# Recurrent cell recast with the batch on the product's partitions: plain fp32 matmuls, gating in gathered layout, gated product transposed back, gate tables in two parts

A Trainium2 kernel in raw Bass, reviewed for correctness before it was run.

## The reference

~~~python
import numpy as np
import jax
import jax.numpy as jnp
def _softmax(x, axis=-1):
    return jax.nn.softmax(x, axis=axis)
def _gelu(x):
    return jax.nn.gelu(x, approximate=True)
def _silu(x):
    return jax.nn.silu(x)
def _sigmoid(x):
    return jax.nn.sigmoid(x)
def _layernorm(x, axis=-1, eps=1e-05):
    m = jnp.mean(x, axis=axis, keepdims=True)
    v = jnp.var(x, axis=axis, keepdims=True)
    return (x - m) / jnp.sqrt(v + eps)
def _scatter_add(tgt, idx, src, axis=0):
    return tgt.at[idx].add(src)
def _segment_sum(src, seg, n):
    return jax.ops.segment_sum(src, seg, n)
kernel_name = 'mk_rec_standalone_d1_rec_r8_3430cf'
def setup_inputs(seed: int=0):
    np.random.seed(seed)
    _w = jnp.asarray
    def _rec_inputs():
        import jax
        import jax.numpy as jnp
        _rk = jax.random.key(seed)
        r_state = -0.000928989 + 1.00043 * jax.random.normal(jax.random.fold_in(_rk, 1), (1024, 256), jnp.float32)
        r_token = jax.random.randint(jax.random.fold_in(_rk, 2), (1024,), 49, 31986, jnp.int32)
        return (r_state, r_token)
    r_state, r_token = _rec_inputs()
    def _L0_rec_setup():
        import jax, jax.numpy as jnp
        import numpy as np
        VOCAB = 4000
        HIDDEN = 256
        NLAYERS = 6
        BATCH = 512
        key = jax.random.key(seed)
        k1, k2, k3, k4 = jax.random.split(key, 4)
        state = jax.random.normal(k1, (BATCH, HIDDEN), dtype=jnp.float32)
        token = jax.random.randint(k2, (BATCH,), 0, VOCAB, dtype=jnp.int32)
        ih = jax.random.normal(k3, (NLAYERS, VOCAB, HIDDEN), dtype=jnp.float32) * 0.02
        hh = jax.random.normal(k4, (NLAYERS, HIDDEN, HIDDEN), dtype=jnp.float32) * 0.02
        return {'state': state, 'token': token, 'ih': ih, 'hh': hh}
    _L0_rec_all = _L0_rec_setup()
    _L0_rec_in = {k: v for k, v in _L0_rec_all.items() if k in ('ih', 'hh')}
    del _L0_rec_all
    return {'r_state': r_state, 'r_token': r_token, 'L0_rec_ih': _L0_rec_in['ih'], 'L0_rec_hh': _L0_rec_in['hh']}
def reference(r_state, r_token, L0_rec_ih, L0_rec_hh):
    import jax
    import jax.numpy as jnp
    def _L0_rec_ref(state, token, ih, hh):
        import jax, jax.numpy as jnp
        import numpy as np
        VOCAB = 4000
        HIDDEN = 256
        NLAYERS = 6
        BATCH = 512
        n_layers = ih.shape[0]
        for i in range(n_layers):
            gate = ih[i][token]
            state = jnp.tanh(state + jnp.matmul(state, hh[i]) * gate)
        return state
    y = _L0_rec_ref(r_state, r_token, L0_rec_ih, L0_rec_hh)
    return y
_drawn_inputs = setup_inputs
def setup_inputs(seed=0):
    import zlib
    import numpy as np
    out = dict(_drawn_inputs(seed))
    spreads = {}
    factors = {'L0_rec_ih': 3.854, 'L0_rec_hh': 3.835}
    for name, (base, spread) in spreads.items():
        noise = np.random.default_rng([zlib.crc32(name.encode()), seed]).standard_normal(out[name].shape)
        drawn = base * np.exp(spread * noise) if base else spread * noise
        out[name] = jnp.asarray(drawn.astype(out[name].dtype))
    for name, factor in factors.items():
        out[name] = (out[name] * factor).astype(out[name].dtype)
    return out
~~~

## The kernel before

This version passed the check below.

~~~python
import concourse.bass as bass
from concourse import mybir
from contextlib import ExitStack
P = 128
BATCH = 1024
HIDDEN = 256
LAYERS = 6
VOCAB = 4000
KC = HIDDEN // P
QUARTERS = 4
LAST_QUARTER = QUARTERS - 1
QB = BATCH // QUARTERS
TILES = BATCH // P
TPQ = TILES // QUARTERS
PART_LAYERS = [2, 2, 2]
PARTS = len(PART_LAYERS)
FIRST_LAYER = [sum(PART_LAYERS[:h]) for h in range(PARTS)]
STEPS = LAYERS * QUARTERS
LAST_LAYER = STEPS - QUARTERS
GATE_BANKS = 4
WARM_UP = 18
TURN_ORDER = [0, 1, 2, 4, 3, 5, 6, 7] + list(range(8, STEPS))
TURN_OF = {n: k for k, n in enumerate(TURN_ORDER)}
WEIGHTS_AFTER = {1: (0, 0), 2: (0, 5), 3: (1, 0), 4: (1, 2), 5: (1, 4)}
POOL_LOW_STATE = [5, 7, 9, 11, 13, 15, 17, 19]
POOL_LOW_WEIGHTS = [1, 2]
def recurrent_cells(nc, state_t, token, gate_rows, hh, out_t):
    f32, f32r = mybir.dt.float32, mybir.dt.float32r
    i32, u32 = mybir.dt.int32, mybir.dt.uint32
    ALU, ACT = mybir.AluOpType, mybir.ActivationFunctionType
    state_v = state_t.rearrange("(c p) (q b) -> q p c b", p=P, q=QUARTERS)
    out_v = out_t.rearrange("(c p) (q b) -> q p c b", p=P, q=QUARTERS)
    w_v = hh.rearrange("l (c p) n -> l p c n", p=P)
    with ExitStack() as ctx:
        def sb(name, shape, dt):
            return ctx.enter_context(nc.sbuf_tensor(name, shape, dt))
        def sem(name):
            return ctx.enter_context(nc.semaphore(name))
        tok = sb("tok", [P, TILES], i32)
        tok_held = sb("tok_held", [P, TILES], f32)
        wrap = sb("wrap", [P, TILES], f32)
        row_of = sb("row_of", [P, TILES], i32)
        gate = [sb(f"gate{h}", [P, TILES, PART_LAYERS[h] * HIDDEN], f32) for h in range(PARTS)]
        gate_t = sb("gate_t", [P, STEPS, KC, QB], f32)
        w = sb("w", [P, LAYERS, KC, HIDDEN], f32)
        wh = sb("wh", [P, LAYERS, KC, HIDDEN], f32r)
        wl = sb("wl", [P, LAYERS, KC, HIDDEN], f32r)
        s = sb("s", [P, QUARTERS, KC, QB], f32)
        sh = sb("sh", [P, QUARTERS, KC, QB], f32r)
        sl = sb("sl", [P, QUARTERS, KC, QB], f32r)
        pre = sb("pre", [P, QUARTERS, KC, QB], f32)
        ident = sb("ident", [P, P], f32)
        prod = [ctx.enter_context(nc.psum_tensor(f"prod{q}", [P, KC, QB], f32)) for q in range(QUARTERS)]
        turned = [ctx.enter_context(nc.psum_tensor(f"turned{b}", [P, KC, QB], f32)) for b in range(GATE_BANKS)]
        last_prod = [prod[LAST_QUARTER], prod[0]]
        tok_in = sem("tok_in")
        state_in = [sem(f"state_in{q}") for q in range(QUARTERS)]
        w_in = [sem(f"w_in{l}") for l in range(LAYERS)]
        gate_in = [[sem(f"gate_in{h}_{t}") for t in range(TILES)] for h in range(PARTS)]
        ident_zero = sem("ident_zero")
        ident_ready = sem("ident_ready")
        index_step = sem("index_step")
        rows_ready = sem("rows_ready")
        wh_ready = sem("wh_ready")
        wl_dve = sem("wl_dve")
        wl_pool = sem("wl_pool")
        sh_ready = sem("sh_ready")
        sl_dve = sem("sl_dve")
        sl_pool = sem("sl_pool")
        gate_turned = sem("gate_turned")
        gate_ready = sem("gate_ready")
        prod_ready = sem("prod_ready")
        gated = sem("gated")
        pre_ready = sem("pre_ready")
        s_ready = sem("s_ready")
        out_done = sem("out_done")
        def wait_wl(eng, l):
            if l in POOL_LOW_WEIGHTS:
                eng.wait_ge(wl_pool, POOL_LOW_WEIGHTS.index(l) + 1)
            else:
                eng.wait_ge(wl_dve, sum(k not in POOL_LOW_WEIGHTS for k in range(l + 1)))
        def wait_sl(eng, n):
            made = n - QUARTERS
            if made in POOL_LOW_STATE:
                eng.wait_ge(sl_pool, POOL_LOW_STATE.index(made) + 1)
            else:
                eng.wait_ge(sl_dve, n + 1 - sum(k <= made for k in POOL_LOW_STATE))
        with nc.Block() as block:
            @block.sync
            def _(sp):
                def load_state(q):
                    sp.dma_start(s[:, q], state_v[q]).then_inc(state_in[q], 16)
                def load_weights(l):
                    sp.dma_start(w[:, l], w_v[l]).then_inc(w_in[l], 16)
                sp.dma_start(tok[:, :], token).then_inc(tok_in, 16)
                load_state(0)
                load_weights(0)
                load_state(1)
                load_state(2)
                sp.wait_ge(rows_ready, 1)
                load_state(3)
                for l in range(1, LAYERS):
                    h, t = WEIGHTS_AFTER[l]
                    sp.wait_ge(gate_in[h][t], 16)
                    load_weights(l)
                for q in range(QUARTERS - 1):
                    sp.wait_ge(s_ready, LAST_LAYER + q + 1)
                    sp.dma_start(out_v[q], s[:, q]).then_inc(out_done, 16)
                for m in range(KC):
                    sp.wait_ge(s_ready, STEPS + m)
                    sp.dma_start(out_v[LAST_QUARTER][:, m], s[:, LAST_QUARTER, m]).then_inc(out_done, 16)
                sp.wait_ge(out_done, 16 * (QUARTERS - 1 + KC))
            @block.gpsimd
            def _(pool):
                nc.gpsimd.memset(ident[:, :], 0.0).then_inc(ident_zero, 1)
                pool.wait_ge(ident_zero, 1)
                nc.gpsimd.affine_select(out=ident[:, :], in_=ident[:, :], compare_op=ALU.not_equal, fill=1.0,
                                        base=0, pattern=[[-1, P]], channel_multiplier=1).then_inc(ident_ready, 1)
                def gather(h, tiles):
                    for t in tiles:
                        nc.gpsimd.indirect_dma_start(
                            gate[h][:, t], None, gate_rows[h],
                            bass.IndirectOffsetOnAxis(row_of[:, t:t + 1].bitcast(u32), 0),
                        ).then_inc(gate_in[h][t], 16)
                def low_weights(l):
                    pool.wait_ge(w_in[l], 16)
                    pool.wait_ge(wh_ready, l + 1)
                    nc.gpsimd.tensor_tensor(wl[:, l], w[:, l], wh[:, l].bitcast(f32), ALU.subtract).then_inc(wl_pool, 1)
                pool.wait_ge(rows_ready, 1)
                gather(0, range(TILES))
                low_weights(1)
                gather(1, range(5))
                low_weights(2)
                gather(1, range(5, TILES))
                for i, n in enumerate(POOL_LOW_STATE):
                    q = n % QUARTERS
                    pool.wait_ge(s_ready, n + 1)
                    nc.gpsimd.tensor_tensor(sl[:, q], s[:, q], sh[:, q].bitcast(f32), ALU.subtract).then_inc(sl_pool, 1)
                    if i < QUARTERS:
                        gather(2, range(i * TPQ, (i + 1) * TPQ))
            @block.scalar
            def _(act):
                def round_weights(l):
                    act.wait_ge(w_in[l], 16)
                    nc.scalar.copy(wh[:, l], w[:, l]).then_inc(wh_ready, 1)
                def round_input(q):
                    act.wait_ge(state_in[q], 16)
                    nc.scalar.copy(sh[:, q], s[:, q]).then_inc(sh_ready, 1)
                def keep_gates(n):
                    k = TURN_OF[n]
                    act.wait_ge(gate_turned, k + 1)
                    nc.scalar.copy(gate_t[:, n], turned[k % GATE_BANKS][:, :, :]).then_inc(gate_ready, 1)
                def tanh(n):
                    q = n % QUARTERS
                    act.wait_ge(pre_ready, n + 1)
                    if n < LAST_LAYER:
                        nc.scalar.activation(sh[:, q], pre[:, q], ACT.Tanh).then_inc(sh_ready, 1)
                    nc.scalar.activation(s[:, q], pre[:, q], ACT.Tanh).then_inc(s_ready, 1)
                round_input(0)
                round_weights(0)
                for q in range(1, QUARTERS):
                    round_input(q)
                keep_gates(0)
                round_weights(1)
                keep_gates(1)
                tanh(0)
                keep_gates(2)
                keep_gates(4)
                keep_gates(3)
                tanh(1)
                tanh(2)
                round_weights(2)
                tanh(3)
                keep_gates(5)
                keep_gates(6)
                tanh(4)
                keep_gates(7)
                tanh(5)
                keep_gates(8)
                for n in range(6, STEPS - 1):
                    tanh(n)
                    if n + 3 < STEPS:
                        keep_gates(n + 3)
                    if n % QUARTERS == 2 and 3 <= n // QUARTERS + 2 < LAYERS:
                        round_weights(n // QUARTERS + 2)
                for m in range(KC):
                    act.wait_ge(pre_ready, STEPS + m)
                    nc.scalar.activation(s[:, LAST_QUARTER, m], pre[:, LAST_QUARTER, m], ACT.Tanh).then_inc(s_ready, 1)
            @block.vector
            def _(dve):
                dve.wait_ge(tok_in, 16)
                nc.vector.tensor_scalar(tok_held[:, :], tok[:, :], -float(VOCAB), float(VOCAB - 1), ALU.max, ALU.min).then_inc(index_step, 1)
                dve.wait_ge(index_step, 1)
                nc.vector.tensor_scalar(wrap[:, :], tok_held[:, :], 0.0, float(VOCAB), ALU.is_lt, ALU.mult).then_inc(index_step, 1)
                dve.wait_ge(index_step, 2)
                nc.vector.tensor_tensor(row_of[:, :], tok_held[:, :], wrap[:, :], ALU.add).then_inc(rows_ready, 1)
                def low_weights(l):
                    dve.wait_ge(w_in[l], 16)
                    dve.wait_ge(wh_ready, l + 1)
                    nc.vector.tensor_tensor(wl[:, l], w[:, l], wh[:, l].bitcast(f32), ALU.subtract).then_inc(wl_dve, 1)
                def low_state(q):
                    nc.vector.tensor_tensor(sl[:, q], s[:, q], sh[:, q].bitcast(f32), ALU.subtract).then_inc(sl_dve, 1)
                def low_input(q):
                    dve.wait_ge(state_in[q], 16)
                    dve.wait_ge(sh_ready, q + 1)
                    low_state(q)
                low_input(0)
                low_weights(0)
                for q in range(1, QUARTERS):
                    low_input(q)
                for n in range(STEPS - 1):
                    l, q = divmod(n, QUARTERS)
                    dve.wait_ge(prod_ready, n + 1)
                    dve.wait_ge(gate_ready, TURN_OF[n] + 1)
                    nc.vector.tensor_tensor(pre[:, q], prod[q][:, :, :], gate_t[:, n], ALU.mult).then_inc(gated, 1)
                    made = 0 if n == 1 else n - 2
                    if (n == 1 or n >= 3) and made < LAST_LAYER and made not in POOL_LOW_STATE:
                        dve.wait_ge(s_ready, made + 1)
                        low_state(made % QUARTERS)
                    dve.wait_ge(gated, n + 1)
                    nc.vector.tensor_tensor(pre[:, q], pre[:, q], s[:, q], ALU.add).then_inc(pre_ready, 1)
                    if q == 0 and 0 < l < LAYERS - 1 and l + 1 not in POOL_LOW_WEIGHTS:
                        low_weights(l + 1)
                q, n = LAST_QUARTER, STEPS - 1
                dve.wait_ge(gate_ready, STEPS)
                for m in range(KC):
                    dve.wait_ge(prod_ready, STEPS + m)
                    nc.vector.tensor_tensor(pre[:, q, m], last_prod[m][:, m], gate_t[:, n, m], ALU.mult).then_inc(gated, 1)
                for m in range(KC):
                    dve.wait_ge(gated, STEPS + m)
                    nc.vector.tensor_tensor(pre[:, q, m], pre[:, q, m], s[:, q, m], ALU.add).then_inc(pre_ready, 1)
            @block.tensor
            def _(pe):
                def turn(k):
                    n = TURN_ORDER[k]
                    l, q = divmod(n, QUARTERS)
                    h = max(h for h in range(PARTS) if FIRST_LAYER[h] <= l)
                    if k >= GATE_BANKS:
                        pe.wait_ge(gate_ready, k - GATE_BANKS + 1)
                    for t in range(TPQ):
                        tile = q * TPQ + t
                        pe.wait_ge(gate_in[h][tile], 16)
                        for c in range(KC):
                            at = (l - FIRST_LAYER[h]) * HIDDEN + c * P
                            last = nc.tensor.transpose(turned[k % GATE_BANKS][:, c, t * P:(t + 1) * P],
                                                       gate[h][:, tile, at:at + P], ident[:, :])
                    last.then_inc(gate_turned, 1)
                def product(n):
                    l, q = divmod(n, QUARTERS)
                    pe.wait_ge(wh_ready, l + 1)
                    pe.wait_ge(sh_ready, n + 1)
                    for m in range(KC):
                        bank = prod[q] if n < STEPS - 1 else last_prod[m]
                        if n == STEPS - 1 and m == 1:
                            pe.wait_ge(gated, LAST_LAYER + 1)
                        passes = [(wh, sh), (wl, sh), (wh, sl)]
                        for i, (a, b) in enumerate(passes):
                            if m == 0 and i == 1:
                                wait_wl(pe, l)
                            if m == 0 and i == 2:
                                wait_sl(pe, n)
                            for c in range(KC):
                                last = nc.tensor.matmul(bank[:, m, :], a[:, l, c, m * P:(m + 1) * P], b[:, q, c, :],
                                                        start=(i == 0 and c == 0), stop=(i == 2 and c == KC - 1))
                        if m == KC - 1 or n == STEPS - 1:
                            last.then_inc(prod_ready, 1)
                pe.wait_ge(ident_ready, 1)
                for _ in range(WARM_UP):
                    nc.tensor.transpose(turned[0][:, 0, 0:P], ident[:, :], ident[:, :])
                product(0)
                product(1)
                turn(0)
                product(2)
                turn(1)
                product(3)
                turn(2)
                turn(3)
                turn(4)
                product(4)
                turn(5)
                turn(6)
                product(5)
                turn(7)
                product(6)
                turn(8)
                for n in range(7, STEPS):
                    product(n)
                    if n + 2 < STEPS:
                        turn(n + 2)
def kernel(r_state, r_token, L0_rec_ih, L0_rec_hh):
    import numpy as _np
    import concourse.bacc as _bacc
    from concourse import mybir as _mybir
    from concourse.bass_utils import run_bass_kernel_spmd as _run
    ih = _np.asarray(L0_rec_ih).transpose(1, 0, 2)
    arrays = {
        "state_t": _np.ascontiguousarray(_np.asarray(r_state).T),
        "token": _np.ascontiguousarray(_np.asarray(r_token).reshape(TILES, P).T),
        "hh": _np.ascontiguousarray(_np.asarray(L0_rec_hh)),
    }
    for h, l in enumerate(FIRST_LAYER):
        arrays[f"gates{h}"] = _np.ascontiguousarray(ih[:, l:l + PART_LAYERS[h]]).reshape(VOCAB, -1)
    nc = _bacc.Bacc("TRN2", target_bir_lowering=False, num_devices=1)
    dram = {n: nc.dram_tensor(f"{n}_dram", a.shape, _mybir.dt.from_np(a.dtype), kind="ExternalInput").ap() for n, a in arrays.items()}
    out_t = nc.dram_tensor("out_t_dram", (HIDDEN, BATCH), _mybir.dt.float32, kind="ExternalOutput").ap()
    recurrent_cells(nc, dram["state_t"], dram["token"], [dram[f"gates{h}"] for h in range(PARTS)], dram["hh"], out_t)
    r = _run(nc, [{f"{n}_dram": a for n, a in arrays.items()}], core_ids=[0])
    return _np.ascontiguousarray(r.results[0]["out_t_dram"].T)
~~~

## The change

The change computes each step's product with batch rows on the partitions, so gathered gate rows multiply it directly and no longer need transposing first. The gated product is then transposed back on TensorE and added to the hidden-major state before the tanh. Plain fp32 matmuls replace the three-pass f32r split, which removes the rounding copies and low parts from ScalarE, VectorE and GpSimd. The gate tables are gathered in two parts, and the last quarter finishes tile by tile using two banks for the products and two for the transposes.

~~~diff
--- before.py
+++ after.py
@@ -11,26 +11,22 @@
 LAST_QUARTER = QUARTERS - 1
 QB = BATCH // QUARTERS
 TILES = BATCH // P
 TPQ = TILES // QUARTERS
-PART_LAYERS = [2, 2, 2]
+PART_LAYERS = [2, 4]
 PARTS = len(PART_LAYERS)
 FIRST_LAYER = [sum(PART_LAYERS[:h]) for h in range(PARTS)]
 STEPS = LAYERS * QUARTERS
 LAST_LAYER = STEPS - QUARTERS
-GATE_BANKS = 4
 WARM_UP = 18
-TURN_ORDER = [0, 1, 2, 4, 3, 5, 6, 7] + list(range(8, STEPS))
-TURN_OF = {n: k for k, n in enumerate(TURN_ORDER)}
-WEIGHTS_AFTER = {1: (0, 0), 2: (0, 5), 3: (1, 0), 4: (1, 2), 5: (1, 4)}
-POOL_LOW_STATE = [5, 7, 9, 11, 13, 15, 17, 19]
-POOL_LOW_WEIGHTS = [1, 2]
+WEIGHTS_AFTER = {1: (0, 1), 2: (0, 5), 3: (1, 0), 4: (1, 2), 5: (1, 4)}
 def recurrent_cells(nc, state_t, token, gate_rows, hh, out_t):
-    f32, f32r = mybir.dt.float32, mybir.dt.float32r
+    f32 = mybir.dt.float32
     i32, u32 = mybir.dt.int32, mybir.dt.uint32
     ALU, ACT = mybir.AluOpType, mybir.ActivationFunctionType
     state_v = state_t.rearrange("(c p) (q b) -> q p c b", p=P, q=QUARTERS)
     out_v = out_t.rearrange("(c p) (q b) -> q p c b", p=P, q=QUARTERS)
+    out_tile = out_t.rearrange("(c p) (t b) -> t p c b", p=P, t=TILES)
     w_v = hh.rearrange("l (c p) n -> l p c n", p=P)
     with ExitStack() as ctx:
         def sb(name, shape, dt):
             return ctx.enter_context(nc.sbuf_tensor(name, shape, dt))
@@ -40,52 +36,31 @@
         tok_held = sb("tok_held", [P, TILES], f32)
         wrap = sb("wrap", [P, TILES], f32)
         row_of = sb("row_of", [P, TILES], i32)
         gate = [sb(f"gate{h}", [P, TILES, PART_LAYERS[h] * HIDDEN], f32) for h in range(PARTS)]
-        gate_t = sb("gate_t", [P, STEPS, KC, QB], f32)
         w = sb("w", [P, LAYERS, KC, HIDDEN], f32)
-        wh = sb("wh", [P, LAYERS, KC, HIDDEN], f32r)
-        wl = sb("wl", [P, LAYERS, KC, HIDDEN], f32r)
         s = sb("s", [P, QUARTERS, KC, QB], f32)
-        sh = sb("sh", [P, QUARTERS, KC, QB], f32r)
-        sl = sb("sl", [P, QUARTERS, KC, QB], f32r)
         pre = sb("pre", [P, QUARTERS, KC, QB], f32)
+        gp = sb("gp", [P, QUARTERS, TPQ, HIDDEN], f32)
         ident = sb("ident", [P, P], f32)
-        prod = [ctx.enter_context(nc.psum_tensor(f"prod{q}", [P, KC, QB], f32)) for q in range(QUARTERS)]
-        turned = [ctx.enter_context(nc.psum_tensor(f"turned{b}", [P, KC, QB], f32)) for b in range(GATE_BANKS)]
+        prod = [ctx.enter_context(nc.psum_tensor(f"prod{q}", [P, TPQ, HIDDEN], f32)) for q in range(QUARTERS)]
+        turned = [ctx.enter_context(nc.psum_tensor(f"turned{q}", [P, KC, QB], f32)) for q in range(QUARTERS)]
         last_prod = [prod[LAST_QUARTER], prod[0]]
+        last_turned = [turned[LAST_QUARTER], turned[0]]
         tok_in = sem("tok_in")
         state_in = [sem(f"state_in{q}") for q in range(QUARTERS)]
         w_in = [sem(f"w_in{l}") for l in range(LAYERS)]
         gate_in = [[sem(f"gate_in{h}_{t}") for t in range(TILES)] for h in range(PARTS)]
         ident_zero = sem("ident_zero")
         ident_ready = sem("ident_ready")
         index_step = sem("index_step")
         rows_ready = sem("rows_ready")
-        wh_ready = sem("wh_ready")
-        wl_dve = sem("wl_dve")
-        wl_pool = sem("wl_pool")
-        sh_ready = sem("sh_ready")
-        sl_dve = sem("sl_dve")
-        sl_pool = sem("sl_pool")
-        gate_turned = sem("gate_turned")
-        gate_ready = sem("gate_ready")
         prod_ready = sem("prod_ready")
         gated = sem("gated")
+        turn_ready = sem("turn_ready")
         pre_ready = sem("pre_ready")
         s_ready = sem("s_ready")
         out_done = sem("out_done")
-        def wait_wl(eng, l):
-            if l in POOL_LOW_WEIGHTS:
-                eng.wait_ge(wl_pool, POOL_LOW_WEIGHTS.index(l) + 1)
-            else:
-                eng.wait_ge(wl_dve, sum(k not in POOL_LOW_WEIGHTS for k in range(l + 1)))
-        def wait_sl(eng, n):
-            made = n - QUARTERS
-            if made in POOL_LOW_STATE:
-                eng.wait_ge(sl_pool, POOL_LOW_STATE.index(made) + 1)
-            else:
-                eng.wait_ge(sl_dve, n + 1 - sum(k <= made for k in POOL_LOW_STATE))
         with nc.Block() as block:
             @block.sync
             def _(sp):
                 def load_state(q):
@@ -105,189 +80,140 @@
                     load_weights(l)
                 for q in range(QUARTERS - 1):
                     sp.wait_ge(s_ready, LAST_LAYER + q + 1)
                     sp.dma_start(out_v[q], s[:, q]).then_inc(out_done, 16)
-                for m in range(KC):
-                    sp.wait_ge(s_ready, STEPS + m)
-                    sp.dma_start(out_v[LAST_QUARTER][:, m], s[:, LAST_QUARTER, m]).then_inc(out_done, 16)
-                sp.wait_ge(out_done, 16 * (QUARTERS - 1 + KC))
+                for t in range(TPQ):
+                    sp.wait_ge(s_ready, STEPS + t)
+                    sp.dma_start(out_tile[LAST_QUARTER * TPQ + t],
+                                 s[:, LAST_QUARTER, :, t * P:(t + 1) * P]).then_inc(out_done, 16)
+                sp.wait_ge(out_done, 16 * (QUARTERS - 1 + TPQ))
             @block.gpsimd
             def _(pool):
                 nc.gpsimd.memset(ident[:, :], 0.0).then_inc(ident_zero, 1)
                 pool.wait_ge(ident_zero, 1)
                 nc.gpsimd.affine_select(out=ident[:, :], in_=ident[:, :], compare_op=ALU.not_equal, fill=1.0,
                                         base=0, pattern=[[-1, P]], channel_multiplier=1).then_inc(ident_ready, 1)
-                def gather(h, tiles):
-                    for t in tiles:
-                        nc.gpsimd.indirect_dma_start(
-                            gate[h][:, t], None, gate_rows[h],
-                            bass.IndirectOffsetOnAxis(row_of[:, t:t + 1].bitcast(u32), 0),
-                        ).then_inc(gate_in[h][t], 16)
-                def low_weights(l):
-                    pool.wait_ge(w_in[l], 16)
-                    pool.wait_ge(wh_ready, l + 1)
-                    nc.gpsimd.tensor_tensor(wl[:, l], w[:, l], wh[:, l].bitcast(f32), ALU.subtract).then_inc(wl_pool, 1)
+                def gather(h, t):
+                    nc.gpsimd.indirect_dma_start(
+                        gate[h][:, t], None, gate_rows[h],
+                        bass.IndirectOffsetOnAxis(row_of[:, t:t + 1].bitcast(u32), 0),
+                    ).then_inc(gate_in[h][t], 16)
                 pool.wait_ge(rows_ready, 1)
-                gather(0, range(TILES))
-                low_weights(1)
-                gather(1, range(5))
-                low_weights(2)
-                gather(1, range(5, TILES))
-                for i, n in enumerate(POOL_LOW_STATE):
-                    q = n % QUARTERS
-                    pool.wait_ge(s_ready, n + 1)
-                    nc.gpsimd.tensor_tensor(sl[:, q], s[:, q], sh[:, q].bitcast(f32), ALU.subtract).then_inc(sl_pool, 1)
-                    if i < QUARTERS:
-                        gather(2, range(i * TPQ, (i + 1) * TPQ))
+                for t in range(TILES):
+                    gather(0, t)
+                for t in range(TILES):
+                    gather(1, t)
             @block.scalar
             def _(act):
-                def round_weights(l):
-                    act.wait_ge(w_in[l], 16)
-                    nc.scalar.copy(wh[:, l], w[:, l]).then_inc(wh_ready, 1)
-                def round_input(q):
-                    act.wait_ge(state_in[q], 16)
-                    nc.scalar.copy(sh[:, q], s[:, q]).then_inc(sh_ready, 1)
-                def keep_gates(n):
-                    k = TURN_OF[n]
-                    act.wait_ge(gate_turned, k + 1)
-                    nc.scalar.copy(gate_t[:, n], turned[k % GATE_BANKS][:, :, :]).then_inc(gate_ready, 1)
                 def tanh(n):
                     q = n % QUARTERS
                     act.wait_ge(pre_ready, n + 1)
-                    if n < LAST_LAYER:
-                        nc.scalar.activation(sh[:, q], pre[:, q], ACT.Tanh).then_inc(sh_ready, 1)
                     nc.scalar.activation(s[:, q], pre[:, q], ACT.Tanh).then_inc(s_ready, 1)
-                round_input(0)
-                round_weights(0)
-                for q in range(1, QUARTERS):
-                    round_input(q)
-                keep_gates(0)
-                round_weights(1)
-                keep_gates(1)
-                tanh(0)
-                keep_gates(2)
-                keep_gates(4)
-                keep_gates(3)
-                tanh(1)
-                tanh(2)
-                round_weights(2)
-                tanh(3)
-                keep_gates(5)
-                keep_gates(6)
-                tanh(4)
-                keep_gates(7)
-                tanh(5)
-                keep_gates(8)
-                for n in range(6, STEPS - 1):
+                for n in range(STEPS - 1):
                     tanh(n)
-                    if n + 3 < STEPS:
-                        keep_gates(n + 3)
-                    if n % QUARTERS == 2 and 3 <= n // QUARTERS + 2 < LAYERS:
-                        round_weights(n // QUARTERS + 2)
-                for m in range(KC):
-                    act.wait_ge(pre_ready, STEPS + m)
-                    nc.scalar.activation(s[:, LAST_QUARTER, m], pre[:, LAST_QUARTER, m], ACT.Tanh).then_inc(s_ready, 1)
+                q = LAST_QUARTER
+                for t in range(TPQ):
+                    act.wait_ge(pre_ready, STEPS + t)
+                    at = slice(t * P, (t + 1) * P)
+                    nc.scalar.activation(s[:, q, :, at], pre[:, q, :, at], ACT.Tanh).then_inc(s_ready, 1)
             @block.vector
             def _(dve):
                 dve.wait_ge(tok_in, 16)
                 nc.vector.tensor_scalar(tok_held[:, :], tok[:, :], -float(VOCAB), float(VOCAB - 1), ALU.max, ALU.min).then_inc(index_step, 1)
                 dve.wait_ge(index_step, 1)
                 nc.vector.tensor_scalar(wrap[:, :], tok_held[:, :], 0.0, float(VOCAB), ALU.is_lt, ALU.mult).then_inc(index_step, 1)
                 dve.wait_ge(index_step, 2)
                 nc.vector.tensor_tensor(row_of[:, :], tok_held[:, :], wrap[:, :], ALU.add).then_inc(rows_ready, 1)
-                def low_weights(l):
-                    dve.wait_ge(w_in[l], 16)
-                    dve.wait_ge(wh_ready, l + 1)
-                    nc.vector.tensor_tensor(wl[:, l], w[:, l], wh[:, l].bitcast(f32), ALU.subtract).then_inc(wl_dve, 1)
-                def low_state(q):
-                    nc.vector.tensor_tensor(sl[:, q], s[:, q], sh[:, q].bitcast(f32), ALU.subtract).then_inc(sl_dve, 1)
-                def low_input(q):
-                    dve.wait_ge(state_in[q], 16)
-                    dve.wait_ge(sh_ready, q + 1)
-                    low_state(q)
-                low_input(0)
-                low_weights(0)
-                for q in range(1, QUARTERS):
-                    low_input(q)
+                def gates_of(n, t):
+                    l, q = divmod(n, QUARTERS)
+                    h = max(h for h in range(PARTS) if FIRST_LAYER[h] <= l)
+                    at = (l - FIRST_LAYER[h]) * HIDDEN
+                    return h, gate[h][:, q * TPQ + t[0]:q * TPQ + t[-1] + 1, at:at + HIDDEN]
+                def gating(n):
+                    q = n % QUARTERS
+                    h, gates = gates_of(n, range(TPQ))
+                    dve.wait_ge(prod_ready, n + 1)
+                    for t in range(TPQ):
+                        dve.wait_ge(gate_in[h][q * TPQ + t], 16)
+                    nc.vector.tensor_tensor(gp[:, q], prod[q][:, :, :], gates, ALU.mult).then_inc(gated, 1)
+                def sum_up(n):
+                    q = n % QUARTERS
+                    dve.wait_ge(turn_ready, n + 1)
+                    nc.vector.tensor_tensor(pre[:, q], turned[q][:, :, :], s[:, q], ALU.add).then_inc(pre_ready, 1)
                 for n in range(STEPS - 1):
-                    l, q = divmod(n, QUARTERS)
-                    dve.wait_ge(prod_ready, n + 1)
-                    dve.wait_ge(gate_ready, TURN_OF[n] + 1)
-                    nc.vector.tensor_tensor(pre[:, q], prod[q][:, :, :], gate_t[:, n], ALU.mult).then_inc(gated, 1)
-                    made = 0 if n == 1 else n - 2
-                    if (n == 1 or n >= 3) and made < LAST_LAYER and made not in POOL_LOW_STATE:
-                        dve.wait_ge(s_ready, made + 1)
-                        low_state(made % QUARTERS)
-                    dve.wait_ge(gated, n + 1)
-                    nc.vector.tensor_tensor(pre[:, q], pre[:, q], s[:, q], ALU.add).then_inc(pre_ready, 1)
-                    if q == 0 and 0 < l < LAYERS - 1 and l + 1 not in POOL_LOW_WEIGHTS:
-                        low_weights(l + 1)
+                    gating(n)
+                    if n > 0:
+                        sum_up(n - 1)
                 q, n = LAST_QUARTER, STEPS - 1
-                dve.wait_ge(gate_ready, STEPS)
-                for m in range(KC):
-                    dve.wait_ge(prod_ready, STEPS + m)
-                    nc.vector.tensor_tensor(pre[:, q, m], last_prod[m][:, m], gate_t[:, n, m], ALU.mult).then_inc(gated, 1)
-                for m in range(KC):
-                    dve.wait_ge(gated, STEPS + m)
-                    nc.vector.tensor_tensor(pre[:, q, m], pre[:, q, m], s[:, q, m], ALU.add).then_inc(pre_ready, 1)
+                for t in range(TPQ):
+                    h, gates = gates_of(n, [t])
+                    dve.wait_ge(prod_ready, STEPS + t)
+                    nc.vector.tensor_tensor(gp[:, q, t:t + 1], last_prod[t][:, t:t + 1, :], gates, ALU.mult).then_inc(gated, 1)
+                    if t == 0:
+                        sum_up(n - 1)
+                for t in range(TPQ):
+                    at = slice(t * P, (t + 1) * P)
+                    dve.wait_ge(turn_ready, STEPS + t)
+                    nc.vector.tensor_tensor(pre[:, q, :, at], last_turned[t][:, :, at], s[:, q, :, at], ALU.add).then_inc(pre_ready, 1)
             @block.tensor
             def _(pe):
-                def turn(k):
-                    n = TURN_ORDER[k]
+                def multiply(n, tiles, banks):
                     l, q = divmod(n, QUARTERS)
-                    h = max(h for h in range(PARTS) if FIRST_LAYER[h] <= l)
-                    if k >= GATE_BANKS:
-                        pe.wait_ge(gate_ready, k - GATE_BANKS + 1)
-                    for t in range(TPQ):
-                        tile = q * TPQ + t
-                        pe.wait_ge(gate_in[h][tile], 16)
+                    for t in tiles:
                         for c in range(KC):
-                            at = (l - FIRST_LAYER[h]) * HIDDEN + c * P
-                            last = nc.tensor.transpose(turned[k % GATE_BANKS][:, c, t * P:(t + 1) * P],
-                                                       gate[h][:, tile, at:at + P], ident[:, :])
-                    last.then_inc(gate_turned, 1)
+                            last = nc.tensor.matmul(banks[t][:, t, :], s[:, q, c, t * P:(t + 1) * P], w[:, l, c, :],
+                                                    start=c == 0, stop=c == KC - 1)
+                    last.then_inc(prod_ready, 1)
+                def wait_state(n):
+                    if n < QUARTERS:
+                        pe.wait_ge(state_in[n], 16)
+                    else:
+                        pe.wait_ge(s_ready, n - QUARTERS + 1)
+                def turns(n, tiles, banks):
+                    q = n % QUARTERS
+                    for t in tiles:
+                        for c in range(KC):
+                            last = nc.tensor.transpose(banks[t][:, c, t * P:(t + 1) * P],
+                                                       gp[:, q, t, c * P:(c + 1) * P], ident[:, :])
+                    last.then_inc(turn_ready, 1)
+                def turn(n):
+                    pe.wait_ge(gated, n + 1)
+                    turns(n, range(TPQ), [turned[n % QUARTERS]] * TPQ)
                 def product(n):
                     l, q = divmod(n, QUARTERS)
-                    pe.wait_ge(wh_ready, l + 1)
-                    pe.wait_ge(sh_ready, n + 1)
-                    for m in range(KC):
-                        bank = prod[q] if n < STEPS - 1 else last_prod[m]
-                        if n == STEPS - 1 and m == 1:
-                            pe.wait_ge(gated, LAST_LAYER + 1)
-                        passes = [(wh, sh), (wl, sh), (wh, sl)]
-                        for i, (a, b) in enumerate(passes):
-                            if m == 0 and i == 1:
-                                wait_wl(pe, l)
-                            if m == 0 and i == 2:
-                                wait_sl(pe, n)
-                            for c in range(KC):
-                                last = nc.tensor.matmul(bank[:, m, :], a[:, l, c, m * P:(m + 1) * P], b[:, q, c, :],
-                                                        start=(i == 0 and c == 0), stop=(i == 2 and c == KC - 1))
-                        if m == KC - 1 or n == STEPS - 1:
-                            last.then_inc(prod_ready, 1)
+                    pe.wait_ge(w_in[l], 16)
+                    wait_state(n)
+                    multiply(n, range(TPQ), [prod[q]] * TPQ)
                 pe.wait_ge(ident_ready, 1)
                 for _ in range(WARM_UP):
                     nc.tensor.transpose(turned[0][:, 0, 0:P], ident[:, :], ident[:, :])
                 product(0)
                 product(1)
+                product(2)
+                product(3)
                 turn(0)
-                product(2)
                 turn(1)
-                product(3)
+                product(4)
                 turn(2)
+                product(5)
                 turn(3)
                 turn(4)
-                product(4)
-                turn(5)
-                turn(6)
-                product(5)
-                turn(7)
-                product(6)
-                turn(8)
-                for n in range(7, STEPS):
+                for n in range(6, STEPS - 1):
                     product(n)
-                    if n + 2 < STEPS:
-                        turn(n + 2)
+                    turn(n - 1)
+                n, q = STEPS - 1, LAST_QUARTER
+                wait_state(n)
+                for t in range(TPQ):
+                    if t == 1:
+                        pe.wait_ge(gated, LAST_LAYER + 1)
+                    multiply(n, [t], last_prod)
+                    if t == 0:
+                        turn(n - 1)
+                for t in range(TPQ):
+                    pe.wait_ge(gated, STEPS + t)
+                    if t == 1:
+                        pe.wait_ge(pre_ready, LAST_LAYER + 1)
+                    turns(n, [t], last_turned)
 def kernel(r_state, r_token, L0_rec_ih, L0_rec_hh):
     import numpy as _np
     import concourse.bacc as _bacc
     from concourse import mybir as _mybir
~~~

## The check

The check is the build for the chip, then a run in the instruction-level simulator with its race detector on. The run must end, and the outputs must be finite and agree with the reference within bounds. The ways it can end:

A. it passes
B. a data race: two accesses to the same memory (SBUF, PSUM or DRAM) that nothing orders, a PSUM bank conflict among them
C. a semaphore race: a wait that different increments can meet, or an increment or clear that is not ordered with a wait and can change what the wait sees
D. deadlock or hang: instructions wait on each other for ever, whether the build finds the cycle, the simulator stops, or the run times out
E. NaN or inf turns up in an output or on the way
F. wrong values: finite, but they differ from the reference by more than the check allows
G. a read of memory that was never written or still holds another tile's data, or an access out of bounds
H. the build refuses the kernel: no space, an operand or instruction that the hardware rules do not allow, or a check of the builder such as low-precision accumulation
I. the chip stops the program with an error

## The review, before the run

**Layout.** `s[:, q, c, t*P:(t+1)*P]` is stationary and `w[:, l, c, :]` is moving, so the product is [128 batch, 256 hidden], summed over `c`. Token tile `q*TPQ+t` puts the same batch rows on the same partitions, so `gates_of` matches. Its column base uses `FIRST_LAYER=[0,2]`, and the host slices are 512 and 1024 columns wide. The transposes return [hidden, c, batch], which is the layout of `s` and `pre`. `out_tile[6+t]` covers batch 768 onward. All shapes agree.

**Space.** SBUF needs about 85 KiB per partition. PSUM holds four `prod` and four `turned` tensors of 2 KiB each, exactly eight banks.

**Counts.** `prod_ready`, `gated`, `turn_ready`, `pre_ready` and `s_ready` each have a single incrementing engine. Each gets 23 increments from steps 0..22 and two from the last step, so waits on `STEPS + t` (24, 25) are met. TensorE issues products and turns in ascending order, so each count names its step. `out_done` reaches 80 from five DMAs, and the only wait is for the total.

**Reuse in steady state.**
- `prod[q]`: before product(n), an earlier turn has waited for at least `gated >= n-3`, so gating(n-4) has read the bank.
- `turned[q]`: before turn(n), TensorE has waited `s_ready >= n-3`. That follows tanh(n-4), and so sum_up(n-4).
- `gp[:, q]`: gating(n+4) needs product(n+4), which waits for tanh(n). tanh(n) follows turn(n).
- `pre[:, q]`: sum_up(n+4) lies behind the same chain through tanh(n).
- `s[:, q]`: tanh(n) follows sum_up(n), which follows product(n), so both readers are finished. For n<4 VectorE has no wait of its own on `state_in`, but TensorE's wait reaches it through `prod_ready`. The earlier kernel also relied on transitive ordering: Pool's read of `s` was ordered before the next tanh through TensorE and VectorE.

**Deadlock.** TensorE runs products 0–3, turn 0, turn 1, product 4, turn 2, product 5, turns 3 and 4, then product(n), turn(n-1). VectorE runs gating(n), sum_up(n-1). Product 4 needs sum_up(0), which needs turn 0, already issued. sum_up(3) needs turn 3, which is behind product 5, which needs only sum_up(1). In steady state product(n) needs sum_up(n-4), which VectorE reaches without product(n). GpSimd's gathers depend only on `rows_ready`, so the SP waits in `WEIGHTS_AFTER` are met.

**Last step.**
- Tile 0 goes into `prod[3]`, where gating(19) is finished. Tile 1 goes into `prod[0]` behind `pe.wait_ge(gated, LAST_LAYER + 1)`, which covers gating(20).
- The transposes use `turned[3]`, freed by `s_ready >= 20`, and `turned[0]`, freed by `pe.wait_ge(pre_ready, LAST_LAYER + 1)`.
- VectorE reads `turned[3]` while TensorE writes `turned[0]`, so the banks differ.
- `gate_in[1][6]` and `[7]` were already waited on in gating(11).

**Accumulation.** Tile 0's group is closed before tile 1's `start` clears the bank's bits. Only written columns are read. Warm-up transposes into `turned[0]` precede turn 0 on the same engine.

**Operand rules.** Each VectorE instruction has at most one PSUM input, GpSimd never touches PSUM, and all matmul and transpose operands are fp32.

**Numerics.** The gated product has a scale near 0.1 against a state near 1. fp32 throughout should be well within bounds.

**Least trusted place.** The last quarter is split by batch, so its halves interleave across `c`. ScalarE writes `s[:, 3, :, 0:128]` while VectorE may be reading `s[:, 3, :, 128:256]`, and `pre` and the output DMA have the same pattern. The bytes are disjoint: 0–511 and 1024–1535 against 512–1023 and 1536–2047. Only a detector using bounding ranges would object. The earlier output DMAs already wrote interleaved DRAM columns with no wait between them.

Chances: A 90%, B 4%, C 1%, D 1%, E 0.5%, F 1.5%, G 0.5%, H 1%, I 0.5%.

Forecast: A

## The result

The version passed the check. It also gave the right result on a Trainium2 chip.

## Why

The riskiest part is the chain that now runs through three engines for every step: product on TensorE, gating on VectorE, transpose on TensorE, sum on VectorE, tanh on ScalarE. Each link has its own semaphore with one incrementing engine. Steps 0 to 22 add 23 to each, and the two tiles of the last step bring it to 24 and 25. The final waits are `STEPS + t`, which is 24 and 25, so no wait is short or early.

**Reuse four steps later.** From step 4 on, the product waits with `pe.wait_ge(s_ready, n - QUARTERS + 1)` before its first matmul. That count means tanh(n-4) is done, which lies behind sum_up(n-4), turn(n-4) and gating(n-4). One wait therefore frees `prod[q]`, `turned[q]`, `gp[:, q]` and `pre[:, q]`. Writing `n - QUARTERS` there would let the product read `s` before its tanh (not run).

**Writes to `s`.** tanh(n) waits for `pre_ready`, raised by sum_up(n), the last reader of the old state. The matmuls that read it came earlier on TensorE than turn(n), on which sum_up(n) waits. On the first four steps VectorE has no `state_in` wait. It is ordered by TensorE's `pe.wait_ge(state_in[n], 16)` followed by `prod_ready`.

**Order on TensorE.** In code order turn(0) stands before product(4), turn(1) before product(5), and in the loop `product(n)` stands before `turn(n - 1)`. product(n) needs no turn later than turn(n-4), which is already issued. Had product(4) been placed before turn(0), TensorE would have waited there for tanh(0), while turn(0), which tanh(0) needs, stood behind it (not run).

**Accumulation.** `multiply` loops over tiles outside and `c` inside, so the group of tile 0 is complete before the `start` of tile 1 in the same bank. The Trainium skill, "PSUM — Partial Sum Buffer", says that a starting matmul clears the written bits of the whole bank in the quadrants it writes. With the loops swapped, the second `c` of tile 0 would overwrite its first half of the sum (not run).

**The last quarter.** Its two tiles use different banks: `last_prod` is `prod[3]` and `prod[0]`, `last_turned` is `turned[3]` and `turned[0]`. VectorE can read one tile's bank while TensorE writes the other's. With a single bank for both transposes, the second could run during VectorE's read of the first (not run). `turned[0]` is released by `pe.wait_ge(pre_ready, LAST_LAYER + 1)`, count 21, raised by sum_up(20). For `prod[0]`, turn(22) has already waited for `gated` at 23, so the later wait for 21 adds nothing.

**Gate rows.** The transposes no longer read `gate`, and the `gate_in` waits moved with the reads to `gating`. The last step has none, but gating(11) waited for tiles 6 and 7 of part 1, which serves layers 2 to 5. All six weight waits are likewise covered: product(20) waits for `w_in[5]`.

**Layout and numbers.** Tile `q*TPQ+t` indexes the same batch rows in the product, the gates and the state. The transpose restores hidden on the partitions. The matmul and transpose operands are fp32, and the outputs stayed within the check's bounds without the high and low parts.

The evidence does not show the size of the error, the speed, or which further waits could be removed. It does not show how the detector compares interleaved ranges; it raised nothing on the split halves of `s`, `pre` and the output.

## On a chip

The check counts a PSUM bank conflict among its data races, and it raised none; where two engines do touch the same part of a bank at once, the Trainium skill, "PSUM — Partial Sum Buffer", says that the chip then raises an error and can return wrong data. This version also gave the right result on a Trainium2 chip, and by the code the engines' accesses to each bank are ordered by semaphores.

## The review in hindsight

The forecast was right. The deciding step was the walk through reuse in steady state together with the order on TensorE: "In steady state product(n) needs sum_up(n-4), which VectorE reaches without product(n)." That sentence closes the cycle, and the list of reuses closes the buffers used again four steps later. Counting to 24 and 25 closed the counts of the split end, and noting that gating(11) had already waited for the last tiles' gate rows closed a place where a wait looks missing.

The place named as least trusted, the interleaved halves of the last quarter, was resolved with byte ranges (0–511 and 1024–1535 against the rest), and the pass agrees.

One remark can be added. The review was right that `pe.wait_ge(gated, LAST_LAYER + 1)` covers tile 1's use of `prod[0]`; `turn(n - 1)` just before it already waits for `gated` at 23, so that wait is redundant.

## What to carry to other kernels

When a stage moves from before a product to after it, list each buffer's last reader again and find the one wait that covers it; here the wait on the new state covers four buffers. Move each input's wait along with the read, and check that steps without a wait follow one that had it. Where two accumulation groups share a PSUM bank, check that one closes before the other starts. Where a last step is split, check that its halves use different banks and count its increments separately.
